# A change to a kernel

A Trainium2 kernel in raw Bass. Each change is traced through the code before it is run; then its result is given, and at the end why.

## The inputs

From the reference program:

~~~python
kernel_name = 'mk_conv_preact_d2_conv_nchw256_c097e9'
~~~

The reference program's inputs, by name, type and shape:

~~~text
x: float32 [4, 256, 64, 64]
L0_conv_cfc: float32 [256, 2]
L0_conv_theta_w: float32 [128, 256]
L0_conv_theta_b: float32 [128]
L0_conv_phi_w: float32 [128, 256]
L0_conv_phi_b: float32 [128]
L0_conv_g_w: float32 [128, 256]
L0_conv_g_b: float32 [128]
L0_conv_out_w: float32 [256, 128]
L0_conv_out_b: float32 [256]
L1_conv_w_qkv: float32 [768, 256]
L1_conv_w_out: float32 [256, 256]
L1_conv_b_out: float32 [256]
L1_conv_g: float32 [256]
~~~

## The kernel

This version passes the check below. Parts that the changes do not touch are left out, as marked.

~~~python
from contextlib import ExitStack
import concourse.bass as bass
from concourse import mybir
ALU = mybir.AluOpType
ACT = mybir.ActivationFunctionType
F32 = mybir.dt.float32
F32R = mybir.dt.float32r
AX = mybir.AxisListType
P = 128
N, C, L = 4, 256, 4096
KT = C // P
CH = C // 2
CK = 512
NCK = L // CK
QT = CK // P
NQ = 4
QW = L // NQ
JQ = QW // P
JT = L // P
GROUPS = 32
GC = C // GROUPS
# ... lines 22 to 27 left out
N_PAR = 13
def nonlocal_block(nc, x, par, wth, wph, wg, wout, x1):
    ctx = ExitStack()
    with ctx:
        def sb(name, shape, dt=F32):
            return ctx.enter_context(nc.sbuf_tensor(name, shape, dt))
        def sem(name):
            return ctx.enter_context(nc.semaphore(name))
        probs = sb("probs", [P, QT * NQ, QW])
        phi_h = sb("phi_h", [P, L], F32R)
        phi_l = sb("phi_l", [P, L], F32R)
        gT_h = sb("gT_h", [P, JT, P], F32R)
        gT_l = sb("gT_l", [P, JT, P], F32R)
        xs = sb("xs", [P, KT, L])
        pT_h = sb("pT_h", [P, 4, CK], F32R)
        pT_l = sb("pT_l", [P, 4, CK], F32R)
        th_h = sb("th_h", [P, CK], F32R)
        th_l = sb("th_l", [P, CK], F32R)
# ... lines 46 to 52 stand in the diff
        wph_h = sb("wph_h", [P, KT, CH], F32R)
# ... lines 54 to 60 stand in the diff
        grp = sb("grp", [P, P])
        tick = sb("tick", [P, 3])
        bst = sb("bst", [P, KT, NCK, 6])
        mv = sb("mv", [P, KT, 2])
        me = sb("me", [P, 2, KT])
        gs = sb("gs", [P, 2, KT])
        sm = sb("sm", [P, 12, KT])
        ab = sb("ab", [P, 3, KT])
        mx = sb("mx", [P, QT, NQ])
        nm = sb("nm", [P, QT])
        den = sb("den", [P, 2, QT, NQ])
        dsum = sb("dsum", [P, 2, QT])
        def of_phi(buf, i):
            return buf[:, i * KT * CK:(i + 1) * KT * CK].rearrange("p (k c) -> p k c", k=KT)
        def of_gT(buf, i):
            tiles = KT * QT
            return buf[:, i * tiles:(i + 1) * tiles, :].rearrange("p (k t) q -> p k (t q)", k=KT)
        def of_pT(buf, i):
            return buf[:, KT * i:KT * (i + 1), :]
        s_h = [of_phi(phi_h, 2), of_phi(phi_h, 3), of_phi(phi_l, 2), of_phi(phi_l, 3),
               of_phi(phi_h, 3), of_pT(pT_h, 0), of_pT(pT_h, 1), of_gT(gT_l, 3)]
        s_l = [of_gT(gT_h, 0), of_gT(gT_h, 1), of_gT(gT_l, 2), of_gT(gT_l, 3),
# ... lines 83 to 88 stand in the diff
        w_loaded = sem("w_loaded")
        x_piece = [sem(f"x_piece{i}") for i in range(PIECES)]
        x_loaded = sem("x_loaded")
        sq_loaded = sem("sq_loaded")
        res_loaded = sem("res_loaded")
        res_free = sem("res_free")
        consts = sem("consts")
        const_step = sem("const_step")
        gp_done = sem("gp_done")
        stats = sem("stats")
        step = sem("step")
        root = sem("root")
        ab_ready = sem("ab_ready")
        wh_ready = sem("wh_ready")
        wl_ready = sem("wl_ready")
        s_ready = sem("s_ready")
# ... lines 105 to 111 left out
        phih_ready = sem("phih_ready")
        g_turned = sem("g_turned")
        gTh_ready = sem("gTh_ready")
        gTl_ready = sem("gTl_ready")
        scored = sem("scored")
        a_used = sem("a_used")
        negmax = sem("negmax")
        exped = sem("exped")
        t_ready = sem("t_ready")
        t_used = sem("t_used")
        pTh_ready = sem("pTh_ready")
        th_mm = sem("th_mm")
        thh_ready = sem("thh_ready")
        thl_ready = sem("thl_ready")
        out_mm = sem("out_mm")
# ... lines 127 to 132 stand in the diff
        def a_idx(n, b, t, c):
            return n * A_IMG + NCK + b * A_BLOCK + t * NQ + c
        def a_tail(n, b):
            behind_scores = 0 if isinstance(b, int) and b == NCK - 1 else QT * NQ
            return n * A_IMG + NCK + (b + 1) * A_BLOCK + behind_scores
        def read(uses):
            return uses + 2
        T_STAGE = JT + 1
        T_IMG = NCK * T_STAGE
        T_INV = JT
        assert T_STAGE % 3 == 0
        def t_base(n, b):
            return n * T_IMG + b * T_STAGE
        def used(uses):
            return uses + 3
        def turned(c):
            return psO[:, :] if c % 2 == 0 else psT[:, 1, :]
        def out_tile(k, has_th):
            return psA[:, 1, k * CK:(k + 1) * CK] if has_th else psA[:, k, 0:CK]
        def cell(par, t, q):
            return probs[:, (t * NQ + q) if par == 0 else (q * NQ + t), :]
        x_v = x.rearrange("n (k p) l -> n p k l", p=P)
        x1_v = x1.rearrange("n (k p) l -> n p k l", p=P)
        block = ctx.enter_context(nc.Block())
        @block.sync
        def _(sp):
            for i in range(PIECES):
                cols = slice(i * (L // PIECES), (i + 1) * (L // PIECES))
                sp.dma_start(xs[:, :, cols], x_v[0, :, :, cols]).then_inc(x_piece[i], 16)
# ... lines 162 to 168 stand in the diff
                sp.dma_start(res[:], x_v[n, :, :, bass.ds(b * CK, CK)]).then_inc(res_loaded, 16)
                if has_th:
                    sp.wait_ge(th_mm, n * NCK + b + 2)
                    sp.dma_start(sq[:], x_v[n, :, :, bass.ds((b + 2) * CK, CK)]).then_inc(sq_loaded, 16)
                sp.wait_ge(a_used, read(a_tail(n, b) + 2))
                sp.dma_start(x1_v[n, :, :, bass.ds(b * CK, CK)], res[:]).then_inc(res_free, 16)
            def load_x(n):
                for k in range(KT):
                    sp.dma_start(xs[:, k, :], x_v[n, :, k, :]).then_inc(x_loaded, 16)
            def image(n, last):
                sp.dma_start(sq[:], x_v[n, :, :, 0:CK]).then_inc(sq_loaded, 16)
                sp.wait_ge(th_mm, n * NCK + 1)
                sp.dma_start(sq[:], x_v[n, :, :, CK:2 * CK]).then_inc(sq_loaded, 16)
                sp.wait_ge(phi_mm, (n + 1) * NCK)
                if last:
                    sp.sem_inc(x_loaded, 16 * KT)
                else:
                    load_x(n + 1)
                with sp.Fori(0, (NCK - 2) // 2) as pair:
                    for e in range(2):
                        stage(n, pair * 2 + e, True)
                stage(n, NCK - 2, False)
                stage(n, NCK - 1, False)
            with sp.Fori(0, N - 1) as n:
                image(n, False)
            image(N - 1, True)
            sp.wait_ge(res_free, 16 * (N * NCK + 1))
# ... lines 196 to 202 stand in the diff
            pool.memset(grp[:], 1.0 / GC).then_inc(const_step, 1)
            pool.wait_ge(const_step, 2)
            pool.affine_select(out=ident[:], in_=ident[:], compare_op=ALU.not_equal, fill=1.0, base=0,
                               pattern=[[-1, P]], channel_multiplier=1).then_inc(consts, 1)
            gv = grp[:].rearrange("p (a c) -> p a c", c=GC)
            pool.affine_select(out=gv, in_=gv, compare_op=ALU.is_ge, fill=0.0, base=0,
                               pattern=[[-GC, P // GC], [0, GC]], channel_multiplier=1).then_inc(const_step, 1)
            pool.wait_ge(const_step, 3)
            pool.affine_select(out=gv, in_=gv, compare_op=ALU.is_ge, fill=0.0, base=GC - 1,
                               pattern=[[GC, P // GC], [0, GC]], channel_multiplier=-1).then_inc(consts, 1)
            def carry(i):
                pool.tensor_tensor(tick[:, i:i + 1], ab[:, 0, 0:1], ab[:, 0, 0:1], ALU.add)
            def s_block(n, b):
                pool.wait_ge(sq_loaded, 16 * (n * NCK + b + 1))
                carry(0)
                for k in range(KT):
                    ins = pool.tensor_scalar(sq[:, k, :], sq[:, k, :], ab[:, 0, k:k + 1], ab[:, 1, k:k + 1],
                                             ALU.mult, ALU.add)
                ins.then_inc(sq_ready, 1)
            def s_chunk(n, c):
                cols = slice(c * CK, (c + 1) * CK)
                for k in range(KT):
# ... lines 225 to 230 stand in the diff
                for k in range(KT):
                    ins = pool.tensor_scalar(res[:, k, :], res[:, k, :], ab[:, 2, k:k + 1], ab[:, 1, k:k + 1],
                                             ALU.mult, ALU.add)
# ... lines 234 to 239 stand in the diff
                s_chunk(n, 0)
                s_chunk(n, 1)
            first_chunks(0)
            with pool.Fori(0, N) as n:
                for c in range(2, NCK):
                    s_chunk(n, c)
                    if c == 3:
                        s_block(n, 0)
                s_block(n, 1)
                with pool.Fori(0, (NCK - 2) // 2) as pair:
                    for e in range(2):
                        stage(n, pair * 2 + e, True)
                stage(n, NCK - 2, False)
                stage(n, NCK - 1, False)
                first_chunks(n + 1)
        @block.tensor
        def _(pe):
            pe.wait_ge(consts, 3)
            pe.wait_ge(w_loaded, 80)
            def three_pass(out, lh, ll, rh, rl, start, stop):
                pe.matmul(out, lh, rh, start=start, stop=False)
                pe.matmul(out, ll, rh, start=False, stop=False)
                return pe.matmul(out, lh, rl, start=False, stop=stop)
            def theta(n, b, out):
                pe.wait_ge(sq_ready, n * NCK + b + 1)
                for k in range(KT):
                    ins = pe.matmul(out, wth_s[:, k, :], sq[:, k, :], start=(k == 0), stop=(k == KT - 1))
                ins.then_inc(th_mm, 1)
            def scores(n, b, t, c):
                pe.wait_ge(a_used, read(a_idx(n, b, t, c) - 1))
                for h in range(2):
                    cols = slice(c * QW + h * CK, c * QW + (h + 1) * CK)
                    q = slice(t * P, (t + 1) * P)
                    ins = three_pass(psA[:, c % 2, h * CK:(h + 1) * CK], th_h[:, q], th_l[:, q],
                                     phi_h[:, cols], phi_l[:, cols], True, True)
                ins.then_inc(scored, 1)
            def turn(n, b, e, par, j):
                base = t_base(n, b)
                if j % JQ == 0:
                    pe.wait_ge(exped, (n * NCK + b + 1) * QT * NQ - NQ + j // JQ + 1)
                pe.wait_ge(t_used, used(base + j - 2))
                for t in range(QT):
                    ins = pe.transpose(psT[:, j % 3, t * P:(t + 1) * P],
                                       cell(par, t, j // JQ)[:, (j % JQ) * P:(j % JQ + 1) * P], ident[:])
                ins.then_inc(t_ready, 1)
            def weigh(n, b, j):
                pe.wait_ge(t_used, used(t_base(n, b) + j + 1))
                s = j % 4
                ins = three_pass(psO[:, :], gT_h[:, j, :], gT_l[:, j, :], pT_h[:, s, :], pT_l[:, s, :],
# ... lines 289 to 295 left out
            def stage(n, b, e, par, has_a, has_th):
                base = t_base(n, b)
                for j in range(1, JQ):
                    turn(n, b, e, par, j)
                    if j >= 2:
                        weigh(n, b, j - 2)
                for t in range(QT - 1):
                    for c in range(NQ):
                        if has_a:
                            scores(n, b + 1, t, c)
                        elif (t, c) == (1, 0):
                            group_means(n + 1)
                        for j in range(JQ * (t + 1) + 2 * c, JQ * (t + 1) + 2 * c + 2):
                            turn(n, b, e, par, j)
                            weigh(n, b, j - 2)
                pe.wait_ge(dg_ready, n * NCK + b + 1)
                pe.wait_ge(t_used, used(base + T_INV - 2))
                pe.matmul(psT[:, T_INV % 3, :], ones[:], dg_h[:].rearrange("p t q -> p (t q)"),
                          start=True, stop=False)
                pe.matmul(psT[:, T_INV % 3, :], ones[:], dg_l[:].rearrange("p t q -> p (t q)"),
                          start=False, stop=True).then_inc(t_ready, 1)
                if has_a:
                    scores(n, b + 1, QT - 1, 0)
                weigh(n, b, JT - 2)
                if has_a:
                    scores(n, b + 1, QT - 1, 1)
                    scores(n, b + 1, QT - 1, 2)
                weigh(n, b, JT - 1)
                if has_a:
                    scores(n, b + 1, QT - 1, 3)
                tail = a_tail(n, b)
# ... lines 327 to 341 stand in the diff
            pe.wait_ge(wh_ready, 1)
            pe.wait_ge(wl_ready, 1)
            with pe.Fori(0, N) as n:
                for c in range(NCK + 1):
                    if c == 3:
                        theta(n, 0, psT[:, 0, :])
                    if c < NCK:
                        pe.wait_ge(sh_ready, n * NCK + c + 1)
                        pe.wait_ge(sl_ready, n * NCK + c + 1)
                        pe.wait_ge(a_used, read(n * A_IMG + c - 1))
                        for w_h, w_l, half, done in ((wg_h, wg_l, 1, g_mm), (wph_h, wph_l, 0, phi_mm)):
                            for k in range(KT):
                                ins = three_pass(psA[:, c % 2, half * CK:(half + 1) * CK], w_h[:, k, :], w_l[:, k, :],
                                                 s_h[c][:, k, :], s_l[c][:, k, :], k == 0, k == KT - 1)
                            ins.then_inc(done, 1)
                    if c >= 1:
# ... lines 358 to 360 left out
                        for t in range(QT):
                            ins = pe.transpose(turned(c - 1)[:, t * P:(t + 1) * P],
                                               probs[:, (c - 1) % 2, t * P:(t + 1) * P], ident[:])
# ... lines 364 to 372 left out
                with pe.Fori(0, (NCK - 2) // 2) as pair:
                    for e in range(2):
                        stage(n, pair * 2 + e, 0, e, True, True)
                stage(n, NCK - 2, 0, 0, True, False)
                stage(n, NCK - 1, 1, 1, False, False)
        @block.scalar
        def _(act):
# ... lines 380 to 389 left out
            def s_high(n, c):
                act.wait_ge(s_ready, n * NCK + c + 1)
                act.activation(s_h[c], xs[:, :, c * CK:(c + 1) * CK], ACT.Copy).then_inc(sh_ready, 1)
            def theta_h(n, b, src):
                act.wait_ge(th_mm, n * NCK + b + 1)
                act.activation(th_h[:], src, ACT.Identity,
                               bias=pr[:, C_THB:C_THB + 1]).then_inc(thh_ready, 1)
            def prob_h(n, b, e, j):
                act.wait_ge(t_ready, t_base(n, b) + j + 1)
                act.activation(pT_h[:, j % 4, :], psT[:, j % 3, :], ACT.Copy).then_inc(pTh_ready, 1)
            def stage(n, b, e, par, has_a, has_th):
                for j in range(JQ):
                    prob_h(n, b, e, j)
                    if j % 2 == 0 and j > 0:
                        exp(n, b, par, QT - 1, j // 2)
                for t in range(QT - 1):
                    for c in range(NQ):
                        if has_a and t >= 1:
                            exp(n, b + 1, 1 - par, t - 1, c)
                        for j in range(JQ * (t + 1) + 2 * c, JQ * (t + 1) + 2 * c + 2):
                            prob_h(n, b, e, j)
                        if not has_a and t == 1 and c >= 1:
                            gate_root(n + 1, c - 1)
# ... lines 413 to 422 stand in the diff
            act.wait_ge(w_loaded, 80)
# ... lines 424 to 430 stand in the diff
            s_high(0, 1)
            with act.Fori(0, N) as n:
                for c in range(NCK + 1):
                    if c == 3:
                        theta_h(n, 0, psT[:, 0, :])
                    if c + 2 < NCK:
                        s_high(n, c + 2)
                    if c < NCK:
                        act.wait_ge(g_mm, n * NCK + c + 1)
                        act.activation(probs[:, c % 2, 0:CK], psA[:, c % 2, CK:2 * CK], ACT.Identity,
                                       bias=pr[:, C_GB:C_GB + 1]).then_inc(g_copied, 1)
                        act.wait_ge(phi_mm, n * NCK + c + 1)
                        act.activation(phi_h[:, c * CK:(c + 1) * CK], psA[:, c % 2, 0:CK], ACT.Identity,
                                       bias=pr[:, C_PHB:C_PHB + 1]).then_inc(phih_ready, 1)
                    if c >= 1:
                        act.wait_ge(g_turned, n * NCK + c)
                        act.activation(gT_h[:, (c - 1) * QT:c * QT, :],
                                       turned(c - 1).rearrange("p (t q) -> p t q", t=QT), ACT.Copy).then_inc(gTh_ready, 1)
# ... lines 449 to 453 left out
                with act.Fori(0, (NCK - 2) // 2) as pair:
                    for e in range(2):
                        stage(n, pair * 2 + e, 0, e, True, True)
                stage(n, NCK - 2, 0, 0, True, False)
                stage(n, NCK - 1, 1, 1, False, False)
        @block.vector
        def _(dve):
            tt, ts_ = dve.tensor_tensor, dve.tensor_scalar
# ... lines 462 to 468 left out
            def gate(n, part):
                first = (0, 3, R1, R2, R3)[part]
                count = [first]
# ... lines 472 to 475 left out
                if part == 0:
# ... lines 477 to 482 left out
                    link(tt(sm[:, 0, :], mean, mean, ALU.mult))
                    link(tt(me[:, 1, :], sm[:, 0, :], var, ALU.add))
                elif part == 1:
                    dve.wait_ge(gp_done, n + 1)
                    link(dve.tensor_copy(gs[:].rearrange("p a k -> p (a k)"), psA[:, 0, 0:2 * KT]))
                    link(tt(sm[:, 1, :], gs[:, 0, :], gs[:, 0, :], ALU.mult))
                    link(tt(sm[:, 2, :], gs[:, 1, :], sm[:, 1, :], ALU.subtract))
                    link(ts_(sm[:, 3, :], sm[:, 2, :], EPS_GN, None, ALU.add))
                    assert count[0] == R1
                elif part == 2:
                    dve.wait_ge(root, 3 * n + 1)
                    link(dve.reciprocal(sm[:, 5, :], sm[:, 4, :]))
                    link(tt(sm[:, 0, :], var, sm[:, 5, :], ALU.mult))
                    link(tt(sm[:, 6, :], sm[:, 0, :], sm[:, 5, :], ALU.mult))
                    link(ts_(sm[:, 7, :], sm[:, 6, :], L / (L - 1.0), EPS_STD, ALU.mult, ALU.add))
                    assert count[0] == R2
                elif part == 3:
                    link(tt(sm[:, 0, :], mean, gs[:, 0, :], ALU.subtract))
                    link(tt(sm[:, 1, :], sm[:, 0, :], sm[:, 5, :], ALU.mult))
                    link(tt(sm[:, 2, :], sm[:, 1, :], pr[:, C_CFC0:C_CFC0 + KT], ALU.mult))
                    dve.wait_ge(root, 3 * n + 2)
                    link(tt(sm[:, 6, :], sm[:, 8, :], pr[:, C_CFC1:C_CFC1 + KT], ALU.mult))
                    link(tt(sm[:, 9, :], sm[:, 2, :], sm[:, 6, :], ALU.add))
                    assert count[0] == R3
                else:
# ... lines 508 to 510 left out
                    link(tt(ab[:, 0, :], sm[:, 0, :], sm[:, 5, :], ALU.mult))
                    link(ts_(ab[:, 2, :], ab[:, 0, :], 1.0, None, ALU.add))
                    dve.scalar_tensor_tensor(out=ab[:, 1, :], in0=gs[:, 0, :], scalar=-1.0, in1=ab[:, 0, :],
                                             op0=ALU.mult, op1=ALU.mult).then_inc(ab_ready, 1)
                    assert count[0] == STEPS
            def s_low(n, c):
                dve.wait_ge(sh_ready, n * NCK + c + 1)
                tt(s_l[c], xs[:, :, c * CK:(c + 1) * CK], s_h[c].bitcast(F32),
                   ALU.subtract).then_inc(sl_ready, 1)
            def evac(n, b, par, t, c):
                dve.wait_ge(scored, (n * NCK + b) * QT * NQ + t * NQ + c + 1)
                dve.tensor_scalar(cell(par, t, c), psA[:, c % 2, :], 1.0, None, ALU.mult, ALU.max,
# ... lines 523 to 526 left out
            def low(out, ps, bias, high):
                if bias is None:
                    return dve.tensor_tensor(out, ps, high.bitcast(F32), ALU.subtract)
                return dve.scalar_tensor_tensor(out=out, in0=ps, scalar=bias, in1=high.bitcast(F32),
                                                op0=ALU.add, op1=ALU.subtract)
            def theta_l(n, b, src, done, count):
                dve.wait_ge(thh_ready, n * NCK + b + 1)
                low(th_l[:], src, pr[:, C_THB:C_THB + 1], th_h[:]).then_inc(done, count)
            def prob_l(n, b, e, j):
                dve.wait_ge(pTh_ready, (n * NCK + b) * JT + j + 1)
                low(pT_l[:, j % 4, :], psT[:, j % 3, :], None, pT_h[:, j % 4, :]).then_inc(t_used, 1)
            def inverse_sums(n, b, par):
# ... lines 539 to 543 left out
                for t in range(QT):
                    ins = dve.tensor_scalar(dg_h[:, t, :], ident[:], dsum[:, 1, t:t + 1], None, ALU.mult)
                ins.then_inc(sums, 1)
                dve.wait_ge(sums, (n * NCK + b) * 3 + 3)
                for t in range(QT):
                    ins = dve.scalar_tensor_tensor(out=dg_l[:, t, :], in0=ident[:], scalar=dsum[:, 1, t:t + 1],
                                                   in1=dg_h[:, t, :].bitcast(F32), op0=ALU.mult, op1=ALU.subtract)
                ins.then_inc(dg_ready, 1)
            def stage(n, b, e, par, has_a, has_th):
                for j in range(1, JQ):
                    prob_l(n, b, e, j)
                for t in range(QT - 1):
                    for c in range(NQ):
                        if has_a:
# ... lines 558 to 562 left out
                        if has_a and (t, c) == (1, 1):
                            dve.wait_ge(x_loaded, 16 * KT * (n + 1))
                            channel_stats(b, 0)
                        if has_a and (t, c) == (1, 3):
                            channel_stats(b, 1).then_inc(stats, 1)
                        if not has_a:
# ... lines 569 to 571 left out
                            elif (t, c) == (1, 1):
                                gate(n + 1, 1)
                            elif (t, c) == (1, 2):
                                gate(n + 1, 2)
                            elif (t, c) == (1, 3):
                                gate(n + 1, 3)
                            elif (t, c) == (2, 0):
                                dve.wait_ge(res_ready, n * NCK + b + 1)
                                gate(n + 1, 4)
                            elif t == 2 and c >= 2:
                                s_low(n + 1, c - 2)
                    if has_a:
                        neg_max(n, b + 1, t)
                if has_a:
                    for c in range(NQ - 1):
# ... lines 587 to 593 stand in the diff
                dve.wait_ge(res_ready, n * NCK + b + 1)
                for k in range(KT):
                    if has_th and k == 1:
                        theta_l(n, b + 2, psA[:, 0, 0:CK], a_used, 1)
                    if has_a and k == 1:
                        prob_l(n, b + 1, 1 - e, 0)
                    dve.wait_ge(out_mm, (n * NCK + b) * KT + k + 1)
                    ins = dve.scalar_tensor_tensor(out=res[:, k, :], in0=out_tile(k, has_th),
                                                   scalar=pr[:, C_OUTB + k:C_OUTB + k + 1], in1=res[:, k, :],
                                                   op0=ALU.add, op1=ALU.add)
                    if k == 1 or not has_th:
                        ins.then_inc(a_used, 1)
            dve.wait_ge(consts, 3)
            for c in range(NCK):
                if c % (NCK // PIECES) == 0:
                    dve.wait_ge(x_piece[c // (NCK // PIECES)], 16)
                chunk_stats(c)
            dve.wait_ge(w_loaded, 80)
# ... lines 612 to 617 stand in the diff
            s_low(0, 1)
            with dve.Fori(0, N) as n:
                for c in range(NCK + 1):
                    if c == 3:
                        theta_l(n, 0, psT[:, 0, :], thl_ready, 1)
                    if c + 2 < NCK:
                        s_low(n, c + 2)
                    if c < NCK:
                        dve.wait_ge(phih_ready, n * NCK + c + 1)
                        low(phi_l[:, c * CK:(c + 1) * CK], psA[:, c % 2, 0:CK], pr[:, C_PHB:C_PHB + 1],
                            phi_h[:, c * CK:(c + 1) * CK]).then_inc(a_used, 1)
                    if c >= 1:
                        dve.wait_ge(gTh_ready, n * NCK + c)
                        js = slice((c - 1) * QT, c * QT)
                        low(gT_l[:, js, :], turned(c - 1).rearrange("p (t q) -> p t q", t=QT), None,
# ... lines 633 to 639 left out
                with dve.Fori(0, (NCK - 2) // 2) as pair:
                    for e in range(2):
                        stage(n, pair * 2 + e, 0, e, True, True)
                stage(n, NCK - 2, 0, 0, True, False)
                stage(n, NCK - 1, 1, 1, False, False)
R1, R2, R3, STEPS = 7, 11, 16, 20
def linear_attention_block(nc, x1, par, wqkv, wout, y):
    ctx = ExitStack()
    with ctx:
        def sb(name, shape, dt=F32):
            return ctx.enter_context(nc.sbuf_tensor("l1_" + name, shape, dt))
        def sem(name):
            return ctx.enter_context(nc.semaphore("l1_" + name))
        xb = sb("xb", [P, 2, KT, L])
        kraw = sb("kraw", [P, KT, L])
        vT = sb("vT", [P, JT, C])
# ... lines 656 to 659 left out
        wh = sb("wh", [P, KT, 3 * C], F32R)
        wl = sb("wl", [P, KT, 3 * C], F32R)
        wo = sb("wo", [P, KT, C])
        kT = sb("kT", [P, KT, CK])
        qs = sb("qs", [P, 2, 2, C])
# ... lines 665 to 671 left out
        pr = sb("pr", [P, N_PAR])
# ... lines 673 to 683 left out
        wf = kraw[:, :, 0:3 * C]
        ke = tf
        mT = kraw[:, 0, 0:2 * C].rearrange("p (g o) -> p g o", g=KT)
        cT = kraw[:, 0, 4 * C:5 * C].rearrange("p (g o) -> p g o", g=KT)
# ... lines 688 to 699 left out
        consts = sem("consts")
# ... lines 701 to 748 left out
        def _(sp):
            for i in range(PIECES):
                cols = slice(i * (L // PIECES), (i + 1) * (L // PIECES))
                sp.dma_start(xb[:, 0, :, cols], x1_v[0, :, :, cols]).then_inc(x_piece[i], 16)
            for dst, src in ((wf, wqkv.rearrange("(k p) o -> p k o", p=P)),
                             (wo[:], wout.rearrange("(k p) o -> p k o", p=P)), (pr[:], par[:, :])):
# ... lines 755 to 768 left out
        def _(pool):
            pool.memset(ident[:], 0.0).then_inc(const_step, 1)
            pool.memset(grp[:], 1.0 / GC).then_inc(const_step, 1)
            pool.memset(omean[:], 1.0 / C).then_inc(consts, 1)
            pool.memset(epsc[:], EPS_LN).then_inc(consts, 1)
            pool.memset(cm[:], 0.0).then_inc(consts, 1)
# ... lines 775 to 777 left out
            pool.affine_select(out=ident[:], in_=ident[:], compare_op=ALU.not_equal, fill=1.0, base=0,
                               pattern=[[-1, P]], channel_multiplier=1).then_inc(consts, 1)
            gv = grp[:].rearrange("p (a c) -> p a c", c=GC)
            pool.affine_select(out=gv, in_=gv, compare_op=ALU.is_ge, fill=0.0, base=0,
                               pattern=[[-GC, P // GC], [0, GC]], channel_multiplier=1).then_inc(const_step, 1)
            pool.wait_ge(const_step, 3)
            pool.affine_select(out=gv, in_=gv, compare_op=ALU.is_ge, fill=0.0, base=GC - 1,
                               pattern=[[GC, P // GC], [0, GC]], channel_multiplier=-1).then_inc(consts, 1)
            def t_low(n, c, buf):
                pool.wait_ge(th_ready, n * NCK + c + 1)
                pool.tensor_tensor(t_l[:, buf, :, :], tf[:], t_h[:, buf, :, :].bitcast(F32),
                                   ALU.subtract).then_inc(tl_ready, 1)
            def q_norm(n, c, h):
                pool.wait_ge(q_inv, n * NP + c * 2 + h + 1)
                v = qs[:, h, :, :].rearrange("p t (a d) -> p (t a) d", d=DH)
                pool.tensor_tensor(v, v, rq[:, h, 2, :].unsqueeze(2).to_broadcast([P, 2 * HEADS, DH]),
                                   ALU.mult).then_inc(q_normed, 1)
# ... lines 795 to 816 left out
        def _(pe):
# ... lines 818 to 821 left out
            pe.wait_ge(consts, 5)
            group_means(0)
            pe.wait_ge(w_loaded, 48)
            for k in range(KT):
                ins = pe.matmul(ps[:, 0, 0:1], omean[:], pr[:, C_BOUT + k:C_BOUT + k + 1],
# ... lines 827 to 830 left out
            def qv(n, c, buf, h, first):
                if first:
# ... lines 833 to 835 left out
                for t in range(2):
                    at = slice((2 * h + t) * P, (2 * h + t + 1) * P)
                    for k in range(KT):
                        for i, (a, b) in enumerate(((t_h, wh), (t_l, wh), (t_h, wl))):
                            ins = pe.matmul(ps[:, 2 * h + t, :], a[:, buf, k, at], b[:, k, 0:2 * C],
                                            start=(k == 0 and i == 0), stop=(k == KT - 1 and i == 2))
                ins.then_inc(qv_mm, 1)
            def k_proj(n, c, buf, o, first):
                if first:
# ... lines 845 to 847 left out
                w = slice((4 + o) * P, (5 + o) * P)
# ... lines 849 to 853 left out
            def q_turn(n, c, h, first):
                pe.wait_ge(q_normed, n * NP + c * 2 + h + 1)
                if not first:
# ... lines 857 to 866 left out
            def chunk_qkv(n, c, buf, first, second=False):
                if not first:
                    pe.wait_ge(tl_ready, n * NCK + c + 1)
                    pe.wait_ge(th_ready, n * NCK + c + 1)
                    qv(n, c, buf, 0, first)
                k_proj(n, c, buf, 0, first)
                if not first:
                    q_turn(n, c - 1, 1, second)
                qv(n, c, buf, 1, first)
                k_proj(n, c, buf, 1, first)
                q_turn(n, c, 0, first)
            def k_turn(n, c, o, first):
                pe.wait_ge(k_exped, n * NS + c * KT + o + 1)
                if not first:
# ... lines 881 to 892 left out
            def y_prod(n, c, par, first):
                if not first:
# ... lines 895 to 904 left out
            with pe.Fori(0, N) as n:
# ... lines 906 to 931 left out
                for g in range(KT):
                    ins = pe.matmul(ps[:, 1, g * C:(g + 1) * C], cT[:, g, :], wo[:, g, :], start=True, stop=True)
# ... lines 934 to 946 left out
        def _(act):
            act.wait_ge(w_loaded, 48)
            for k in range(KT):
                act.activation(wh[:, k, 0:C], wf[:, k, 0:C], ACT.Copy)
                act.activation(wh[:, k, C:2 * C], wf[:, k, 2 * C:3 * C], ACT.Copy)
                act.activation(wh[:, k, 2 * C:3 * C], wf[:, k, C:2 * C], ACT.Copy).then_inc(wh_ready, 1)
            act.wait_ge(consts, 5)
            def t_high(n, c, buf):
                act.wait_ge(t_normed, n * NCK + c + 1)
                act.activation(t_h[:, buf, :, :], tf[:], ACT.Copy).then_inc(th_ready, 1)
# ... lines 957 to 959 left out
            def v_copy(n, c, h):
                act.activation(vT[:, bass.ds(c * QT + 2 * h, 2), :], ps[:, 2 * h:2 * h + 2, C:2 * C],
                               ACT.Copy).then_inc(v_copied, 1)
            def q_copy(n, c, h):
                act.wait_ge(q_turned, n * NP + c * 2 + h + 1)
                act.activation(q[:, :, bass.ds(c * CK + h * 2 * P, 2 * P)],
                               ps[:, 6 + h, :].rearrange("p (o t) -> p o t", o=KT), ACT.Copy).then_inc(q_copied, 1)
            def chunk_qkv(n, c, buf, first, more):
                if more and not first:
# ... lines 969 to 971 left out
                if not first:
# ... lines 973 to 980 left out
            def k_exp(n, c, o, first):
                if first:
# ... lines 983 to 992 left out
            def y_copy(n, c, par, first):
                if not first:
# ... lines 995 to 1038 left out
        def _(dve):
            def heads(ap):
                return ap.rearrange("p t (a d) -> p t a d", d=DH)
            def t_norm(n, c, half, first=False):
                if not first:
                    dve.wait_ge(tl_ready, n * NCK + c)
                for k in range(KT):
                    ins = dve.tensor_scalar(tf[:, k, :], xb[:, half, k, chunk(c)], ab[:, 0, k:k + 1],
                                            ab[:, 1, k:k + 1], ALU.mult, ALU.add)
                ins.then_inc(t_normed, 1)
            def q_shift(n, c, h):
                i = n * NP + c * 2 + h
                dve.wait_ge(qv_mm, i + 1)
                src = heads(ps[:, 2 * h:2 * h + 2, 0:C])
                dve.tensor_reduce(rq[:, h, 0, :], src, AX.X, ALU.max).then_inc(q_maxed, 1)
                dve.wait_ge(q_maxed, i + 1)
                dve.tensor_tensor(heads(qs[:, h, :, :]), src,
                                  rq[:, h, 0, :].rearrange("p (t a) -> p t a", t=2).unsqueeze(3)
                                  .to_broadcast([P, 2, HEADS, DH]), ALU.subtract).then_inc(q_shifted, 1)
            def q_sum(n, c, h):
                i = n * NP + c * 2 + h
                dve.wait_ge(q_exped, i + 1)
                dve.tensor_reduce(rq[:, h, 1, :], heads(qs[:, h, :, :]), AX.X, ALU.add).then_inc(q_summed, 1)
                dve.wait_ge(q_summed, i + 1)
                dve.reciprocal(rq[:, h, 2, :], rq[:, h, 1, :]).then_inc(q_inv, 1)
            def k_copy(n, c, o):
                dve.wait_ge(k_mm, n * NS + c * KT + o + 1)
                dve.tensor_scalar(kraw[:, o, chunk(c)], ps[:, 4 + o, :], 1.0, None, ALU.mult, ALU.max,
# ... lines 1067 to 1071 left out
            def kT_copy(n, c, o, first):
                if not first:
# ... lines 1074 to 1076 left out
            def z_and_y(n, c, par, half):
                dve.wait_ge(rstd_ready, n * NCK + c + 1)
                for o in range(KT):
                    ins = tt(yb[:, par, o, :], yb[:, par, o, :], rstd[:, par, :], ALU.mult)
                ins.then_inc(z_ready, 1)
                dve.wait_ge(z_ready, n * NCK + c + 1)
                for o in range(KT):
                    at = xb[:, half, o, chunk(c)]
                    ins = dve.scalar_tensor_tensor(out=at, in0=yb[:, par, o, :], scalar=pr[:, C_LNG + o:C_LNG + o + 1],
                                                   in1=at, op0=ALU.mult, op1=ALU.add)
                ins.then_inc(y_ready, 1)
            tt = dve.tensor_tensor
            mean, var = mv[:, :, 0], mv[:, :, 1]
            class Steps:
                def __init__(self, sem, first, done=0):
                    self.sem, self.first, self.done = sem, first, done
                def __call__(self, ins):
                    self.done += 1
                    ins.then_inc(self.sem, 1)
                    dve.wait_ge(self.sem, self.first + self.done)
            def channel_means(n):
# ... lines 1098 to 1104 left out
                link(tt(sm[:, 0, :], mean, mean, ALU.mult))
                link(tt(me[:, 1, :], sm[:, 0, :], var, ALU.add))
            def norm_columns(n):
# ... lines 1108 to 1110 left out
                link(tt(sm[:, 1, :], gs[:, 0, :], gs[:, 0, :], ALU.mult))
                link(tt(sm[:, 2, :], gs[:, 1, :], sm[:, 1, :], ALU.subtract))
# ... lines 1113 to 1116 left out
                link(dve.scalar_tensor_tensor(out=ab[:, 1, :], in0=gs[:, 0, :], scalar=-1.0, in1=ab[:, 0, :],
                                              op0=ALU.mult, op1=ALU.mult))
# ... lines 1119 to 1132 left out
            dve.wait_ge(consts, 5)
# ... lines 1134 to 1136 left out
            dve.tensor_scalar(bc[:], pr[:, C_BOUT:C_BOUT + KT], bsum[:], None,
                              ALU.subtract).then_inc(bc_ready, 1)
            for k in range(KT):
                dve.wait_ge(wh_ready, k + 1)
                for dst, src in ((0, 0), (C, 2 * C), (2 * C, C)):
                    ins = dve.tensor_tensor(wl[:, k, dst:dst + C], wf[:, k, src:src + C],
                                            wh[:, k, dst:dst + C].bitcast(F32), ALU.subtract)
                ins.then_inc(wl_ready, 1)
            dve.tensor_reduce(wsum[:, 0, :], wo[:], AX.X, ALU.add).then_inc(wo_step, 1)
            dve.wait_ge(wo_step, 1)
            dve.tensor_scalar(wsum[:, 1, :], wsum[:, 0, :], -1.0 / C, None, ALU.mult).then_inc(wo_step, 1)
            dve.wait_ge(wo_step, 2)
            for k in range(KT):
                ins = dve.tensor_scalar(wo[:, k, :], wo[:, k, :], wsum[:, 1, k:k + 1], None, ALU.add)
            ins.then_inc(wo_step, 1)
            t_norm(0, 1, 0)
            q_shift(0, 0, 0)
            with dve.Fori(0, N // 2) as two:
              for half in range(2):
# ... lines 1156 to 1167 stand in the diff
                    chunk_qk(c)
                chunk_qk(NCK - 1, last=True)
                dve.wait_ge(x_loaded[1 - half], two * 16 * KT + 16 * KT)
                for o in range(KT):
                    kT_copy(n, 0, o, True)
                chunk_stats(0, 1 - half)
                with dve.Fori(1, NCK) as c:
                    for o in range(KT):
                        kT_copy(n, c, o, False)
                    chunk_stats(c, 1 - half)
                mlink = Steps(m_step, n * M_STEPS)
                dve.wait_ge(k_exped, (n + 1) * NS)
                mlink(dve.tensor_reduce(kcol[:, 1, :], kst[:, :, 1, :], AX.X, ALU.add))
                mlink(dve.reciprocal(kcol[:, 2, :], kcol[:, 1, :]))
                dve.wait_ge(ctx_mm, (n + 1) * NS)
                for g in range(KT):
                    for a in range(P // DH):
                        r = slice(a * DH, (a + 1) * DH)
                        ins = dve.tensor_scalar(cm[r, g, r], ps[r, 6 + g, r], DH ** -0.5 / L, None, ALU.mult)
                mlink(ins)
                dve.wait_ge(m_mm, 2 * n + 1)
                mlink(dve.tensor_copy(kraw[:, 0, 4 * C:5 * C], ps[:, 0, 0:KT * P]))
                channel_means(n + 1)
                dve.wait_ge(m_mm, 2 * n + 2)
                for g in range(KT):
                    ins = dve.tensor_scalar(mT[:, g, :], ps[:, 1, g * C:(g + 1) * C], kcol[:, 2, g:g + 1], None,
                                            ALU.mult)
# ... lines 1195 to 1205 left out
def program(nc, x, par, wth, wph, wg, wout, wqkv, wo, y):
    x1 = nc.dram_tensor("x1_between", [N, C, L], F32, kind="Internal").ap()
    nonlocal_block(nc, x, par, wth, wph, wg, wout, x1)
    linear_attention_block(nc, x1, par, wqkv, wo, y)
def kernel(**inputs):
# ... lines 1211 to 1216 left out
    par = np.concatenate([columns(a) for a in (
        i["L0_conv_cfc"][:, 0], i["L0_conv_cfc"][:, 1], i["L0_conv_theta_b"], i["L0_conv_phi_b"], i["L0_conv_g_b"],
        i["L0_conv_out_b"], i["L1_conv_b_out"], i["L1_conv_g"])], axis=1)
    arrays = {"x": i["x"].reshape(N, C, L), "par": par, "wth": i["L0_conv_theta_w"].T, "wph": i["L0_conv_phi_w"].T,
              "wg": i["L0_conv_g_w"].T, "wout": i["L0_conv_out_w"].T, "wqkv": i["L1_conv_w_qkv"].T,
# ... lines 1222 to 1227 left out
    args.append(nc.dram_tensor("out_y", [N, C, L], F32, kind="ExternalOutput").ap())
    program(nc, *args)
    r = run_bass_kernel_spmd(nc, [fed], core_ids=[0])
    return r.results[0]["out_y"].reshape(N, C, 64, 64)
~~~

## The check

Each version is built for the chip and then run in the instruction-level simulator with its race detector on. The run must end, and the outputs must be finite and agree with the reference within bounds. A version can fail by a data race, a semaphore race, a deadlock, NaN or inf, wrong values, a read of memory that it has not written, or a refusal by the build. The simulator fills memory that was never written with NaN and refuses most reads of bytes that still belong to an earlier tile.

## Change 1, to the kernel above

~~~diff
--- before.py
+++ after.py
@@ -46,7 +46,8 @@
         sq = sb("sq", [P, KT, CK])
         res = sb("res", [P, KT, CK])
         o_n = sb("o_n", [P, CK])
-        rb = sb("rb", [P, CK])
+        o_h = sb("o_h", [P, CK], F32R)
+        o_l = sb("o_l", [P, CK], F32R)
         dg_h = sb("dg_h", [P, QT, P], F32R)
         dg_l = sb("dg_l", [P, QT, P], F32R)
         wth_s = sb("wth_s", [P, KT, CH])
@@ -54,7 +55,8 @@
         wph_l = sb("wph_l", [P, KT, CH], F32R)
         wg_h = sb("wg_h", [P, KT, CH], F32R)
         wg_l = sb("wg_l", [P, KT, CH], F32R)
-        wout_s = sb("wout_s", [P, C])
+        wout_h = sb("wout_h", [P, C], F32R)
+        wout_l = sb("wout_l", [P, C], F32R)
         pr = sb("pr", [P, N_PAR])
         ident = sb("ident", [P, P])
         ones = sb("ones", [P, P], F32R)
@@ -83,6 +85,7 @@
                of_gT(gT_h, 3), of_pT(pT_l, 0), of_pT(pT_l, 1), of_gT(gT_h, 3)]
         wph_s, wg_s = (probs[:, 12, i * KT * CH:(i + 1) * KT * CH].rearrange("p (k c) -> p k c", k=KT)
                        for i in range(2))
+        wout_s = probs[:, 13, 0:C]
         psA = ctx.enter_context(nc.psum_tensor("psA", [P, 2, 2 * CK], F32))
         psT = ctx.enter_context(nc.psum_tensor("psT", [P, 3, CK], F32))
         psO = ctx.enter_context(nc.psum_tensor("psO", [P, CK], F32))
@@ -127,6 +130,8 @@
         sums = sem("sums")
         dg_ready = sem("dg_ready")
         rb_ready = sem("rb_ready")
+        oh_ready = sem("oh_ready")
+        ol_ready = sem("ol_ready")
         pv_done = sem("pv_done")
         A_BLOCK = QT * NQ + 2
         A_IMG = NCK + NCK * A_BLOCK + 2
@@ -162,7 +167,7 @@
             for dst, src in ((wth_s[:], wth.rearrange("(k p) o -> p k o", p=P)),
                              (wph_s, wph.rearrange("(k p) o -> p k o", p=P)),
                              (wg_s, wg.rearrange("(k p) o -> p k o", p=P)),
-                             (wout_s[:], wout[:, :]), (pr[:], par[:, :])):
+                             (wout_s, wout[:, :]), (pr[:], par[:, :])):
                 sp.dma_start(dst, src).then_inc(w_loaded, 16)
             def stage(n, b, has_th):
                 sp.wait_ge(res_free, 16 * (n * NCK + b + 1))
@@ -196,7 +201,7 @@
         @block.gpsimd
         def _(pool):
             pool.memset(ident[:], 0.0).then_inc(const_step, 1)
-            pool.memset(rb[:, 0:P], 1.0).then_inc(consts, 1)
+            pool.memset(o_n[:, 0:P], 1.0).then_inc(consts, 1)
             pool.memset(tick[:, 0:1], 0.0).then_inc(res_free, 16)
             pool.memset(tick[:, 1:2], 0.0).then_inc(t_used, 3)
             pool.memset(tick[:, 2:3], 0.0).then_inc(a_used, 2)
@@ -225,7 +230,10 @@
                     ins = pool.tensor_scalar(xs[:, k, cols], xs[:, k, cols], ab[:, 0, k:k + 1], ab[:, 1, k:k + 1],
                                              ALU.mult, ALU.add)
                 ins.then_inc(s_ready, 1)
-            def stage(n, b, has_th):
+            def out_low(n, b):
+                pool.wait_ge(oh_ready, n * NCK + b + 1)
+                pool.tensor_tensor(o_l[:], o_n[:], o_h[:].bitcast(F32), ALU.subtract).then_inc(ol_ready, 1)
+            def stage(n, b, has_th, last=False):
                 pool.wait_ge(res_loaded, 16 * (n * NCK + b + 1))
                 carry(2)
                 for k in range(KT):
@@ -234,6 +242,9 @@
                 ins.then_inc(res_ready, 1)
                 if has_th:
                     s_block(n, b + 2)
+                if last:
+                    first_chunks(n + 1)
+                out_low(n, b)
             def first_chunks(n):
                 pool.wait_ge(ab_ready, n + 1)
                 carry(1)
@@ -250,8 +261,7 @@
                     for e in range(2):
                         stage(n, pair * 2 + e, True)
                 stage(n, NCK - 2, False)
-                stage(n, NCK - 1, False)
-                first_chunks(n + 1)
+                stage(n, NCK - 1, False, True)
         @block.tensor
         def _(pe):
             pe.wait_ge(consts, 3)
@@ -327,15 +337,16 @@
                 if has_th:
                     pe.wait_ge(a_used, read(tail - 1))
                     theta(n, b + 2, psA[:, 0, 0:CK])
-                pe.wait_ge(t_used, used(base + T_INV + 1))
+                pe.wait_ge(ol_ready, n * NCK + b + 1)
                 for k in range(KT):
                     if has_th:
                         if k == 0:
                             pe.wait_ge(a_used, read(tail))
                     else:
                         pe.wait_ge(a_used, read(tail - 1 + k))
-                    pe.matmul(out_tile(k, has_th), wout_s[:, k * P:(k + 1) * P], o_n[:],
-                              start=True, stop=True).then_inc(out_mm, 1)
+                    w = slice(k * P, (k + 1) * P)
+                    three_pass(out_tile(k, has_th), wout_h[:, w], wout_l[:, w], o_h[:], o_l[:],
+                               True, True).then_inc(out_mm, 1)
                     if has_a and k == (0 if has_th else 1):
                         turn(n, b + 1, 1 - e, 1 - par, 0)
             group_means(0)
@@ -413,10 +424,13 @@
                         if not has_a and t == 2 and c >= 2:
                             s_high(n + 1, c - 2)
                 act.wait_ge(t_ready, t_base(n, b) + T_INV + 1)
-                act.activation(rb[:], psT[:, T_INV % 3, :], ACT.Copy).then_inc(rb_ready, 1)
+                act.activation(o_n[:], psT[:, T_INV % 3, :], ACT.Copy).then_inc(rb_ready, 1)
                 if has_a:
                     for c in range(NQ):
                         exp(n, b + 1, 1 - par, QT - 2, c)
+                act.wait_ge(t_used, used(t_base(n, b) + T_INV + 1))
+                act.activation(o_h[:], o_n[:], ACT.Copy).then_inc(oh_ready, 1)
+                if has_a:
                     exp(n, b + 1, 1 - par, QT - 1, 0)
                 if has_th:
                     theta_h(n, b + 2, psA[:, 0, 0:CK])
@@ -424,7 +438,8 @@
             for i in range(3):
                 gate_root(0, i)
             act.wait_ge(consts, 3)
-            act.activation(ones[:], rb[:, 0:P], ACT.Copy)
+            act.activation(ones[:], o_n[:, 0:P], ACT.Copy)
+            act.activation(wout_h[:], wout_s, ACT.Copy)
             act.activation(wph_h[:], wph_s, ACT.Copy)
             act.activation(wg_h[:], wg_s, ACT.Copy).then_inc(wh_ready, 1)
             s_high(0, 0)
@@ -587,7 +602,7 @@
                         evac(n, b + 1, 1 - par, QT - 1, c)
                 dve.wait_ge(pv_done, n * NCK + b + 1)
                 dve.wait_ge(rb_ready, n * NCK + b + 1)
-                dve.tensor_tensor(o_n[:], psO[:], rb[:], ALU.mult).then_inc(t_used, 1)
+                dve.tensor_tensor(o_n[:], psO[:], o_n[:], ALU.mult).then_inc(t_used, 1)
                 if has_a:
                     evac(n, b + 1, 1 - par, QT - 1, NQ - 1)
                     neg_max(n, b + 1, QT - 1)
@@ -612,6 +627,7 @@
             for part in range(5):
                 gate(0, part)
             dve.wait_ge(wh_ready, 1)
+            tt(wout_l[:], wout_s, wout_h[:].bitcast(F32), ALU.subtract)
             tt(wph_l[:], wph_s, wph_h[:].bitcast(F32), ALU.subtract)
             tt(wg_l[:], wg_s, wg_h[:].bitcast(F32), ALU.subtract).then_inc(wl_ready, 1)
             s_low(0, 0)
@@ -1156,12 +1172,15 @@
                 n = two * 2 + half
                 def chunk_qk(c, first=False, last=False):
                     for h in range(2):
-                        if not (first and h == 0):
+                        if first and h == 0:
+                            q_sum(n, c, 0)
+                        else:
                             q_shift(n, c, h)
                         k_copy(n, c, h)
                         if last:
                             k_max(n, h)
-                        q_sum(n, c, h)
+                        if not (first and h == 0):
+                            q_sum(n, c, h)
                 chunk_qk(0, first=True)
                 with dve.Fori(1, NCK - 1) as c:
                     t_norm(n, c + 1, half)
~~~

### Trace

1. Diff, hunk by hunk.
 - `rb` goes; `o_h`, `o_l` [P,512] F32R come.
 - `wout_s` as an allocation goes; `wout_h`, `wout_l` [P,256] F32R come.
 - `wout_s` becomes `probs[:, 13, 0:C]`.
 - Semaphores `oh_ready`, `ol_ready` are added.
 - The wout DMA writes the new view.
 - The 1.0 memset goes to `o_n[:, 0:P]`.
 - Pool gains `out_low`, and `first_chunks(n + 1)` moves inside the last `stage`.
 - PE waits on `ol_ready` instead of `t_used` and does three-pass out matmuls.
 - ACT copies the inverse into `o_n`, later makes `o_h`, and at startup makes `ones` and `wout_h`.
 - DVE multiplies `o_n` in place and makes `wout_l`.
 - The second block calls `q_sum(n, c, 0)` before `k_copy` on the first chunk.

2. Space. The listing with the diff prints every allocation of the first block.
 - The large ones before the change, in KiB: probs 64, phi 32, gT 32, xs 32, pT 16, th 4, sq 4, res 4, o_n 2, rb 2, dg 4, wth_s 1, wph/wg h and l 4, wout_s 1. That is 202. With ident, ones and grp at 0.5 each it is 203.5 KiB = 208384 bytes.
 - The small ones: pr 52, tick 12, bst 384, mv, me and gs 48, sm 96, ab 24, mx 64, nm 16, den 128, dsum 32 = 856. The sum is 209240.
 - The change adds 4096+2048 and removes 2048+1024, so +3072 gives 212312 bytes.
 - The Trainium skill's SBUF page leaves about 208 KiB on trn2. The slack is about 500 bytes. Rounding the small tensors to 64 bytes costs 360 more, so it still fits, narrowly. PSUM is untouched at 4+3+1 banks.

3. Who writes `wout_s` before its first read? The fourth DMA of the `w_loaded` loop; ACT and DVE each wait for 80 = 5×16. `wout[:, :]` is [128,256], which matches `probs[:, 13, 0:C]`.
 - Can slot 13 be overwritten early? The prologue uses `probs[:, c % 2, 0:CK]`, slots 0 and 1, while wph/wg sit in slot 12.
 - The first score that fills slot 13 is `cell(0, 3, 1)`. It is written by DVE after `scored`, and PE scores only after `wl_ready`.
 - ACT's read precedes its `wh_ready` increment, for which DVE waits. DVE's own read precedes its `wl_ready` increment, for which PE waits. Closed.

4. Are `wout_h` and `wout_l` ready for PE? `wout_h` is issued before `wg_h`, whose completion raises `wh_ready`; `wout_l` comes before the `wl_ready` instruction on DVE. The skill describes both queues as strict FIFO. PE waits for both semaphores before image 0.

5. `ones`: the Pool memset of `o_n[:, 0:P]` raises `consts`, and ACT waits for 3 before `act.activation(ones[:], o_n[:, 0:P], ACT.Copy)`. The next write of `o_n` is ACT's, in the first stage, after its `t_ready` wait, and PE raises `t_ready` only after its wait for `wh_ready`, which ACT raises behind the `ones` copy. Closed.

6. `o_n` over a stage. Take n=0, b=0: base 0, T_INV 32.
 - ACT waits `t_ready` ≥ 33, writes `o_n` from psT bank 2 and raises `rb_ready`. DVE waits `pv_done` 1 and `rb_ready` 1, multiplies element by element in place and raises `t_used`.
 - The initial memset gives 3, prob_l for j=0..31 gives 32, and this one makes 36. ACT waits `used(33)` = 36. DVE issues `prob_l(n, 1, ..., 0)` only later, at k == 1, so 36 means precisely that the multiply finished.
 - Middle, n=1, b=3: base 264+99=363. The wait is 363+33+3=399, with the same place in the sequence.
 - Last, n=3, b=7: base 792+231=1023, wait 1059. Closed.

7. Pool reads `o_n` and `o_h` after `oh_ready` ≥ n*8+b+1, whose ACT instruction followed the `t_used` wait. Does ACT's next write of `o_n` overtake Pool's read? ACT must see `t_ready` of the next T_INV matmul, which PE issues after `pe.wait_ge(ol_ready, n * NCK + b + 1)`. Pool has finished by then.
 - The next `o_h` write comes after the next block's `pv_done` and multiply, which come after PE's out matmuls in order. `o_l` is rewritten only after that `oh_ready`. All three write-after-read hazards close.

8. What did PE's removed `t_used` wait protect? The read of `o_n`, now replaced, and the release of psO. The chain `ol_ready` ← `oh_ready` ← `t_used` implies the old condition. `weigh` and `turn` also keep their own waits.

9. Can the new ACT wait close a cycle? Before it, ACT has done all of `prob_h`, the inverse copy and `exp(..., QT - 2, c)`. DVE's multiply needs evacuations (3,0..2), `pv_done` and `rb_ready`.
 - PE issues the scores and the last `weigh` before its `ol_ready` wait, and theta as well. The postponed `exp(QT - 1, 0)` and `theta_h` are needed only by PE's `turn(n, b + 1, ..., 0)` and DVE's `theta_l`, both behind out_mm of k=0.
 - That out matmul needs `ol_ready` and evacuation (3,3), not those two. No cycle.

10. Pool order. `s_block(n, b + 2)` waits for an sq load that SP starts after theta b+1, an earlier theta. Then comes `out_low(n, b)`. PE's theta b+2 needs `sq_ready`, which precedes `out_low`, so this is consistent.
 - In stage 7, ACT's `s_high(n + 1, ...)` comes before the inverse copy and DVE's `s_low` before the multiply, and both need `s_ready`, `s_low` through `s_high`. `first_chunks(n + 1)` stands before `out_low` there, which feeds them. It waits `ab_ready` from gate part 4, which waits `res_ready`, raised at the head of the same Pool stage. The last image follows the same path with N.

11. Operands. Pool touches only SBUF. `three_pass` gets F32R on both sides and fills one 512-column bank; its start flags are true, false, false. It returns the last matmul, so `out_mm` still rises once per k. The bank waits on `a_used` remain in front. DVE's multiply has a single PSUM input.

12. Second block: `q_sum(n, 0, 0)` now precedes `k_copy(n, 0, 0)`. It waits `q_exped` for a shift already issued. ACT's exp order is in lines left out. The printed PE order for the first chunk has `k_proj` 0 ahead of `q_turn`, so k_mm does not wait for `q_normed`. Increment orders of `q_summed` and `q_inv` stay by index. No printed line makes q_exped depend on `k_copy`.

13. Forecast: no race or cycle follows from the printed lines. The riskiest access is ACT's reuse of `o_n` for the next inverse while Pool may be reading it; PE's `ol_ready` wait ahead of the next T_INV matmul closes it. What remains is the thin space margin and the unseen `q_exped` order. The version is expected to pass.

Verdict before the run: it passes the check (chance of passing: 85 in 100).

### Result

The version passed the check.

## Why change 1 passed

A near version deadlocked:

~~~text
DeadlockException: Deadlock detected!
simulate(): machine quiescent with 14 timeline(s) still parked — deadlock:
  Core 0: ACT waits for PL, PL waits for ACT.
  The program has branches, so an instruction said to be still to come may never run.
  Core 0: ACT is stuck at I-3685 (Activation, kernel.py:402): s_ready (Sem118) is 8 and must be >= 9. PL I-321 (TensorScalarPtr, kernel.py:230) adds 1 on each pass of its loop, and PL is stuck in that loop at I-428; 7 more instructions would add to it.
[cut]
~~~

From that version to this one:

~~~diff
--- before.py
+++ after.py
@@ -234,5 +234,5 @@
                 pool.wait_ge(oh_ready, n * NCK + b + 1)
                 pool.tensor_tensor(o_l[:], o_n[:], o_h[:].bitcast(F32), ALU.subtract).then_inc(ol_ready, 1)
-            def stage(n, b, has_th):
+            def stage(n, b, has_th, last=False):
                 pool.wait_ge(res_loaded, 16 * (n * NCK + b + 1))
                 carry(2)
@@ -243,4 +243,6 @@
                 if has_th:
                     s_block(n, b + 2)
+                if last:
+                    first_chunks(n + 1)
                 out_low(n, b)
             def first_chunks(n):
@@ -260,6 +262,5 @@
                         stage(n, pair * 2 + e, True)
                 stage(n, NCK - 2, False)
-                stage(n, NCK - 1, False)
-                first_chunks(n + 1)
+                stage(n, NCK - 1, False, True)
         @block.tensor
         def _(pe):
~~~

The riskiest place is Pool's program order in an image's last stage. `out_low` waits for `oh_ready`. ACT raises that only at the end of its stage, after `s_high(n + 1, c - 2)`, which waits `s_ready` ≥ (n+1)*8+1. Those increments come from `s_chunk`, called by `first_chunks(n + 1)` on the same Pool queue. The line that keeps it right is `first_chunks(n + 1)` under `if last:`, ahead of `out_low(n, b)`.

The near version called `first_chunks(n + 1)` after `stage(n, NCK - 1, False)`. There Pool stops in `out_low` and ACT stops in `s_high`. The message agrees: "ACT waits for PL, PL waits for ACT", with `s_ready` at 8 and needing 9, which is n=0: eight chunks of image 0 done, the first of image 1 missing. The message does not name the wait at I-428, but among Pool's printed waits in the first block only the `oh_ready` wait is on a semaphore that ACT raises.

In the passing order, `first_chunks` needs `ab_ready` from gate part 4, which needs `res_ready`, raised earlier in that Pool stage. The deciding rule is the code's: each engine's wait blocks its later instructions, so the cross-engine waits must form no cycle.

On a chip. No chip run of this version is shown, and a pass in the simulator leaves that open.

The trace in hindsight. The forecast was right. Step 10 decided it: `first_chunks(n + 1)` "stands before `out_low` there, which feeds them", the very order whose absence deadlocked the near version. The last step instead names the reuse of `o_n` as the riskiest access; that one is closed too, by PE's `ol_ready` wait. Recounted: 203.5 KiB is the sum of the large items and the three 0.5 KiB ones as printed (64+32+32+32+16+4+4+4+2+2+4+1+4+1+1.5 = 203.5), so step 2's 203.5 holds; 212312 and the slack of about 500 follow. Waits 36, 399 and 1059 hold. Step 12 rested on left-out lines about `q_exped`, and the result settles the thin space margin, and that order for the simulator.

To carry over. When a new wait for a late result of another engine is put on an in-order queue, check that work that other engine needs earlier, such as the next image's first chunks, is issued on that queue before the wait.
